# A change to a kernel

A Trainium2 kernel in Tile. Each change is traced through the code before it is run; then its result is given, and at the end why.

## The inputs

From the reference program:

~~~python
kernel_name = 'mk_adj_resnorm_d4_adj_256_1f9602'
~~~

The reference program's inputs, by name, type and shape:

~~~text
x: float32 [4096, 256]
adj: float32 [4096, 4096]
L0_gnn_W: float32 [512, 256]
L0_gnn_b: float32 [256]
L1_gnn_W1: float32 [64, 256]
L1_gnn_W2: float32 [64, 64]
L1_gnn_W3: float32 [64, 256]
L1_gnn_U1: float32 [2, 256, 256]
L1_gnn_U2: float32 [2, 256, 256]
L1_gnn_ln_g: float32 [256]
L1_gnn_ln_b: float32 [256]
L2_gnn_weight: float32 [513, 256]
L2_gnn_bias: float32 [256]
L3_gnn_W: float32 [256, 256]
L3_gnn_b: float32 [256]
~~~

## The kernel

This version passes the check below.

~~~python
import math
from contextlib import ExitStack
import numpy as np
import concourse.bass as bass
import concourse.tile as tile
from concourse import mybir
from concourse.masks import make_identity
from concourse._compat import with_exitstack
F32 = mybir.dt.float32
I32 = mybir.dt.int32
U8 = mybir.dt.uint8
F32R = mybir.dt.float32r
AF = mybir.ActivationFunctionType
ALU = mybir.AluOpType
AX = mybir.AxisListType
PSUM = bass.MemoryType.PSUM
DRAM = bass.MemoryType.DRAM
P = 128
D = 256
DA = 64
STEPS = 2
TOP_P = 0.9
LN_EPS = 1e-5
UPPER = -4096
BITS_HI = 0x3F800001
ALL_BITS = 30
NG = 16
PROBES = 5
LATER = 4
MATCHES_LATER = 3
MATCHES = 1
PAD = 8 * MATCHES_LATER
AIM = 0.65
TINY = 1e-18
@with_exitstack
def gnn_stack(ctx, tc, x, adjt, adjn, w0, b0, w1, w2t, w3t, u1t, u2t, ln_g, ln_b, w2, b2, w3, b3, out):
    nc = tc.nc
    N = x.shape[0]
    NT = N // P
    LC = min(512, N)
    NLC = N // LC
    JP = min(8, NT)
    NJP = NT // JP
    J0 = min(4, NT)
    BITS_LO = int(np.array(0.09 / N, np.float32).view(np.int32))
    const = ctx.enter_context(tc.tile_pool(name="const", bufs=1))
    xpool = ctx.enter_context(tc.tile_pool(name="xpool", bufs=1))
    hpool = ctx.enter_context(tc.tile_pool(name="hpool", bufs=1))
    work = ctx.enter_context(tc.tile_pool(name="work", bufs=2))
    dram = ctx.enter_context(tc.tile_pool(name="dram", bufs=1, space=DRAM))
    ps_two = ctx.enter_context(tc.tile_pool(name="ps_two", bufs=1, space=PSUM))
    ps_acc = ctx.enter_context(tc.tile_pool(name="ps_acc", bufs=1, space=PSUM))
    ps_tr = ctx.enter_context(tc.tile_pool(name="ps_tr", bufs=2, space=PSUM))
    ps_lg = ctx.enter_context(tc.tile_pool(name="ps_lg", bufs=2, space=PSUM))
    mm_bank = ps_two.tile([P, 2, D], F32, name="mm_bank")
    acc_bank = ps_two.tile([P, 2, D], F32, name="acc_bank")
    turns = {"mm": 0, "acc": 0}
    def half(bank):
        turns[bank] ^= 1
        return (mm_bank if bank == "mm" else acc_bank)[:, turns[bank], :]
    keys = ExitStack()
    kS = keys.enter_context(tc.tile_pool(name="keys", bufs=1)).tile([P, N], F32R, name="kS")
    ident = const.tile([P, P], F32, name="ident")
    make_identity(nc, ident)
    ones_col = const.tile([P, 1], F32, name="ones_col")
    nc.vector.memset(ones_col, 1.0)
    mhalf = const.tile([P, 1], F32, name="mhalf")
    nc.vector.memset(mhalf, -0.5)
    rs = const.tile([P, NT], F32, name="rs")
    dinv = const.tile([P, NT], F32, name="dinv")
    nef = const.tile([P, NT], F32, name="nef")
    wq_sb = const.tile([P, 2, 2 * DA], F32, name="wq_sb")
    w3t_sb = const.tile([P, 2, 2 * DA], F32, name="w3t_sb")
    x1_d = dram.tile([N, D], F32, name="x1_d")
    x2_d = dram.tile([N + LATER * P, D], F32, name="x2_d")
    x3_d = dram.tile([N, D], F32, name="x3_d")
    xa_d = dram.tile([N, D], F32, name="xa_d")
    xf1_d = dram.tile([N, D], F32, name="xf1_d")
    k_d = dram.tile([P, N], F32, name="k_d")
    xf_d = dram.tile([N, D], F32, name="xf_d")
    list_d = dram.tile([(LATER + 1) * P, 1], I32, name="list_d")
    h_d = dram.tile([N, D], F32, name="h_d")
    def rows(t, it):
        return t[it * P : (it + 1) * P, :]
    def all_rows(t):
        return t.rearrange("(t p) d -> p t d", p=P)
    def load_w(pool, src, name):
        t = pool.tile([P, src.shape[0] // P, src.shape[1]], F32, name=name)
        nc.scalar.dma_start(t, src.rearrange("(c p) o -> p c o", p=P))
        return t
    def load_bcast(pool, src, name):
        t = pool.tile([P, src.shape[0]], F32, name=name)
        nc.scalar.dma_start(t, src[None, :].to_broadcast([P, src.shape[0]]))
        return t
    def adj_piece(pool, src, it, c, tag, jp=JP, bufs=4):
        t = pool.tile([P, jp, P], F32R, tag=tag, name=f"{tag}_{it}_{c}", bufs=bufs)
        nc.gpsimd.dma_start(t, src[it, :, c * jp : (c + 1) * jp, :])
        return t
    def split(up, dst, src):
        nc.vector.tensor_scalar(up, src.bitcast(I32), UPPER, None, op0=ALU.bitwise_and)
        nc.scalar.copy(dst[:, :, :D], up.bitcast(F32))
        nc.vector.tensor_sub(dst[:, :, D:], src, up.bitcast(F32))
    def load_halves(scratch, src, queue):
        xh = hpool.tile([P, NT, 2 * D], F32R, tag="H", name="xh")
        W = J0 * D
        for c in range(NT // J0):
            s = slice(c * J0, (c + 1) * J0)
            t, up = (scratch[:, k * W : (k + 1) * W].rearrange("p (j d) -> p j d", d=D) for k in (c % 2, 2 + c % 2))
            queue.dma_start(t, all_rows(src)[:, s, :])
            split(up.bitcast(I32), xh[:, s, :], t)
        return xh
    def adj_matmul(pool, acc, it, halves, jp, each=None):
        for c in range(NT // jp):
            a = adj_piece(pool, adjt, it, c, "adjt", jp)
            for j in range(jp):
                jt = c * jp + j
                nc.tensor.matmul(acc, a[:, j, :], halves(jt), start=(jt == 0), stop=(jt == NT - 1))
            if each is not None:
                each(c, a)
    def transposed(*srcs):
        n = 2 * len(srcs)
        ps = ps_tr.tile([P, 4, P], F32, tag="tr", name="tr")
        for s, src in enumerate(srcs):
            for c in range(2):
                nc.tensor.transpose(ps[:, 2 * s + c, :], src[:, c * P : (c + 1) * P], ident)
        t = work.tile([P, 4, P], F32, tag="xt", name="xt")
        nc.scalar.copy(t[:, :n, :], ps[:, :n, :])
        return t
    def ln_stats(t):
        st = work.tile([P, 6], F32, tag="bn6", name="bn6")
        nc.vector.bn_stats(st, t)
        mv = work.tile([P, 2], F32, tag="bn2", name="bn2")
        nc.vector.bn_aggr(mv, st)
        ve = work.tile([P, 1], F32, tag="ve", name="ve")
        nc.vector.tensor_scalar(ve, mv[:, 1:2], LN_EPS, None, op0=ALU.add)
        r = work.tile([P, 1], F32, tag="rstd", name="rstd")
        nc.gpsimd.tensor_tensor(r, ve, mhalf, op=ALU.pow)
        return mv, r
    def ln_apply(dst, t, stats):
        mv, r = stats
        nc.vector.tensor_scalar(dst, t, mv[:, 0:1], r, op0=ALU.subtract, op1=ALU.mult)
    def upper(ps):
        up = work.tile([P, P], I32, tag="upk", name="upk")
        nc.vector.tensor_scalar(up, ps.bitcast(I32), UPPER, None, op0=ALU.bitwise_and)
        return up.bitcast(F32)
    def make_keys(xt, dst):
        ps = half("mm")
        for c in range(2):
            nc.tensor.matmul(ps[:, :P], w3t_sb[:, c, :], xt[:, c, :], start=(c == 0), stop=(c == 1))
        up = upper(ps[:, :P])
        nc.scalar.copy(dst[:DA, :], up[:DA, :])
        nc.vector.tensor_sub(dst[DA:, :], ps[DA:, :P], up[DA:, :])
    with tc.tile_pool(name="l0", bufs=1) as l0, tc.tile_pool(name="l0w", bufs=2) as l0w:
        x0h = load_halves(l0.tile([P, 4 * J0 * D], F32, name="scratch"), x, nc.scalar)
        w0_sb = load_w(l0, w0, "w0_sb")
        b0_sb = load_bcast(l0, b0, "b0_sb")
        w1_sb = l0.tile([DA, D], F32, name="w1_sb")
        nc.scalar.dma_start(w1_sb, w1)
        w2t_sb = l0.tile([DA, DA], F32, name="w2t_sb")
        nc.scalar.dma_start(w2t_sb, w2t)
        for c in range(2):
            ps = half("mm")
            nc.tensor.matmul(ps[:, :DA], w1_sb[:, c * P : (c + 1) * P], w2t_sb, start=True, stop=True)
            for h in range(2):
                nc.scalar.copy(wq_sb[:, c, h * DA : (h + 1) * DA], ps[:, :DA])
        for h in range(2):
            nc.scalar.dma_start(w3t_sb[:, :, h * DA : (h + 1) * DA], w3t.rearrange("(c p) o -> p c o", p=P))
        x1 = xpool.tile([P, NT, D], F32, tag="X", name="x1")
        def l0_main(it):
            acc = ps_acc.tile([P, 512], F32, tag=("acc", "nef")[it % 2], name="acc")
            sums = l0w.tile([P, P, NJP], F32, tag="sums", name="sums")
            ds = l0w.tile([P, P], F32, tag="ds", name="ds")
            def partial(c, a):
                nc.vector.tensor_reduce(sums[:, :, c], a.bitcast(F32).rearrange("p j i -> p i j"), axis=AX.X, op=ALU.add)
            adj_matmul(l0w, acc, it, lambda jt: x0h[:, jt, :], JP, partial)
            nc.vector.tensor_reduce(ds, sums, axis=AX.X, op=ALU.add)
            return acc, ds
        def l0_end(it, acc, ds):
            pd = half("acc")
            nc.tensor.matmul(pd[:, 0:1], ds, ones_col, start=True, stop=True)
            deg = pd[:, 0:1]
            rd = work.tile([P, 1], F32, tag="rdeg", name="rdeg")
            nc.vector.tensor_scalar(rd, deg, 1.0, None, op0=ALU.max)
            nc.vector.reciprocal(rd, rd)
            d1 = work.tile([P, 1], F32, tag="deg1", name="deg1")
            nc.vector.tensor_scalar(d1, deg, 1.0, None, op0=ALU.add)
            nc.vector.reciprocal(rs[:, it : it + 1], d1)
            nc.gpsimd.tensor_tensor(dinv[:, it : it + 1], d1, mhalf, op=ALU.pow)
            agg = l0w.tile([P, D], F32, tag="agg", name="agg")
            nc.scalar.activation(agg, acc[:, :D], AF.Copy, scale=rd)
            nc.vector.scalar_tensor_tensor(agg, acc[:, D:], rd, agg, op0=ALU.mult, op1=ALU.add)
            xi = l0w.tile([P, D], F32, tag="x0i", name="x0i")
            nc.scalar.dma_start(xi, rows(x, it))
            xt = transposed(xi, agg)
            ps = half("mm")
            for c in range(4):
                nc.tensor.matmul(ps, xt[:, c, :], w0_sb[:, c, :], start=(c == 0), stop=(c == 3))
            t = l0w.tile([P, D], F32, tag="t", name="t")
            nc.vector.tensor_add(t, ps, b0_sb)
            nc.vector.scalar_tensor_tensor(t, t, 0.0, xi, op0=ALU.max, op1=ALU.add)
            ln_apply(x1[:, it, :], t, ln_stats(t))
            nc.sync.dma_start(rows(x1_d, it), x1[:, it, :])
            make_keys(transposed(x1[:, it, :]), kS[:, it * P : (it + 1) * P])
        run = None
        for it in range(NT):
            new = l0_main(it)
            if run is not None:
                l0_end(it - 1, *run)
            run = new
        l0_end(NT - 1, *run)
    with tc.tile_pool(name="l1", bufs=1) as l1, tc.tile_pool(name="l1w", bufs=2) as l1w:
        g_sb = load_bcast(l1, ln_g, "g_sb")
        lb_sb = load_bcast(l1, ln_b, "lb_sb")
        cur = {}
        ones_sq = l1.tile([P, P], F32, name="ones_sq")
        nc.vector.memset(ones_sq, 1.0)
        before = l1.tile([P, P], F32, name="before")
        nc.gpsimd.affine_select(before, ones_sq, pattern=[[1, P]], compare_op=ALU.is_gt, fill=0.0, base=0,
                                channel_multiplier=-1)
        ident_r = l1.tile([P, P], F32R, name="ident_r")
        nc.vector.tensor_copy(ident_r, ident)
        upto = l1.tile([P, PAD], F32, name="upto")
        nc.gpsimd.iota(upto, pattern=[[1, PAD]], base=0, channel_multiplier=0, allow_small_or_imprecise_dtypes=True)
        spare = l1.tile([P, 1], F32, name="spare")
        nc.gpsimd.iota(spare, pattern=[[0, 1]], base=LATER * P, channel_multiplier=1, allow_small_or_imprecise_dtypes=True)
        spare0 = l1.tile([P, 1], F32, name="spare0")
        nc.vector.memset(spare0, 0.0)
        blank = l1.tile([P, LATER], I32, name="blank")
        nc.gpsimd.iota(blank, pattern=[[P, LATER]], base=N, channel_multiplier=1)
        nc.sync.dma_start(list_d[: LATER * P, :].rearrange("(k p) o -> p (k o)", p=P), blank)
        def load_u(n):
            for name, src in (("u1", u1t), ("u2", u2t)):
                t = l1.tile([P, 2, D], F32, tag=name, name=name)
                nc.scalar.dma_start(t, src[n].rearrange("(c p) o -> p c o", p=P))
                cur[name] = t
        def query(xi):
            xt = transposed(xi)
            ps = half("mm")
            for c in range(2):
                nc.tensor.matmul(ps[:, :P], wq_sb[:, c, :], xt[:, c, :], start=(c == 0), stop=(c == 1))
            up = upper(ps[:, :P])
            q = [work.tile([P, P], F32R, tag=f"q{k}", name=f"q{k}") for k in range(2)]
            nc.scalar.copy(q[0], up)
            nc.vector.tensor_sub(q[1], ps[:, :P], up)
            return q
        def logits_chunk(l, q, c):
            s = slice(c * LC, (c + 1) * LC)
            pl = ps_lg.tile([P, 512], F32, tag="lg", name="lg")
            for k in range(2):
                nc.tensor.matmul(pl[:, :LC], q[k], kS[:, s], start=(k == 0), stop=(k == 1))
            nc.scalar.copy(l[:, s], pl[:, :LC])
        def new_logits():
            l = l1w.tile([P, N + PAD], F32, tag="e", name="e", bufs=3)
            nc.vector.memset(l[:, N:], -1.0)
            return l
        def small(tag, w=1, dt=F32, bufs=2):
            return work.tile([P, w], dt, tag=tag, name=tag, bufs=bufs)
        GW = max(N // NG, 8)
        ngr = N // GW
        def groups(src, dst, ngr=ngr):
            for g in range(ngr):
                nc.vector.max(dst[:, 8 * g : 8 * g + 8], src[:, g * GW : (g + 1) * GW])
        def exp_rows(st):
            e = st["e"][:, :N]
            st["z"] = z = small("z")
            nc.scalar.activation(e, e, AF.Exp, bias=st["m"], scale=1.0, accum_out=z)
            st["thr"] = small("thr")
            nc.vector.tensor_scalar(st["thr"], z, TOP_P, None, op0=ALU.mult)
        def peak_groups(st):
            st["cand"] = cand = small("cand", 8 * ngr)
            groups(st["e"], cand)
            st["m"] = m = small("m")
            nc.vector.tensor_reduce(m, cand, axis=AX.X, op=ALU.max)
            nc.vector.tensor_scalar(m, m, -1.0, None, op0=ALU.mult)
            st["base"] = None
        def peak(st):
            st["m"] = m = small("m")
            nc.vector.tensor_reduce(m, st["e"][:, :N], axis=AX.X, op=ALU.max)
            nc.vector.tensor_scalar(m, m, -1.0, None, op0=ALU.mult)
        def bracket(st):
            e, thr = st["e"][:, :N], st["thr"]
            lo, hi, pr = small("lo", 2, I32), small("hi", 2, I32), small("pr", 2, I32)
            mass = {id(t): t[:, 1:2].bitcast(F32) for t in (lo, hi, pr)}
            junk = l1.tile([P, N], U8, tag="s", name="junk")
            nc.vector.memset(lo[:, 0:1], BITS_LO)
            nc.vector.tensor_copy(mass[id(lo)], st["z"])
            nc.vector.memset(hi[:, 0:1], BITS_HI)
            nc.vector.memset(mass[id(hi)], 0.0)
            for k in range(PROBES):
                if k == 0:
                    nc.vector.memset(pr[:, 0:1], (BITS_LO + BITS_HI) // 2)
                else:
                    a, b, c = small("pa"), small("pb"), small("pc")
                    nc.vector.tensor_sub(a, mass[id(hi)], thr)
                    nc.vector.tensor_sub(b, mass[id(lo)], mass[id(hi)])
                    nc.vector.tensor_sub(c, lo[:, 0:1], hi[:, 0:1])
                    nc.vector.reciprocal(b, b)
                    nc.vector.scalar_tensor_tensor(a, a, -AIM, b, op0=ALU.mult, op1=ALU.mult)
                    nc.vector.tensor_scalar(a, a, 0.05, None, op0=ALU.max)
                    nc.vector.scalar_tensor_tensor(a, a, 0.95, c, op0=ALU.min, op1=ALU.mult)
                    nc.vector.tensor_add(pr[:, 0:1], a, hi[:, 0:1])
                nc.vector.scalar_tensor_tensor(junk, e, pr[:, 0:1].bitcast(F32), e, op0=ALU.is_ge, op1=ALU.mult,
                                               accum_out=mass[id(pr)])
                f = small("pf", 1, I32)
                nc.vector.tensor_tensor(f, mass[id(pr)], thr, op=ALU.is_ge)
                nc.vector.copy_predicated(lo, f.to_broadcast([P, 2]), pr)
                f = small("pf", 1, I32)
                nc.vector.tensor_tensor(f, mass[id(pr)], thr, op=ALU.is_lt)
                nc.vector.copy_predicated(hi, f.to_broadcast([P, 2]), pr)
            st["base"] = mass[id(hi)]
            st["cand"] = cand = small("cand", 8 * ngr)
            for c in range(NQ):
                part = l1.tile([P, QW], F32, tag="s", name="part")
                q = slice(c * QW, (c + 1) * QW)
                nc.vector.scalar_tensor_tensor(part, e[:, q], hi[:, 0:1].bitcast(F32), e[:, q], op0=ALU.is_lt, op1=ALU.mult)
                groups(part, cand[:, c * 8 * ngr // NQ : (c + 1) * 8 * ngr // NQ], ngr // NQ)
        def pick(st, rounds):
            cand, thr, base = st["cand"], st["thr"], st["base"]
            W = 8 * rounds
            top = small("top", W + 1)
            nc.vector.tensor_reduce(top[:, W:], cand.rearrange("p (g k) -> p g k", k=8)[:, :, 7], axis=AX.X, op=ALU.max)
            for r in range(rounds):
                t8 = top[:, 8 * r : 8 * r + 8]
                nc.vector.max(t8, cand)
                if r + 1 < rounds:
                    nc.vector.match_replace(cand, t8, cand, -3e38)
            cs = small("cs", W + 1)
            if base is None:
                nc.vector.memset(cs[:, 0:1], 0.0)
                te = small("te", W + 1)
                nc.scalar.activation(te, top, AF.Exp, bias=st["m"], scale=1.0)
            else:
                nc.vector.tensor_copy(cs[:, 0:1], base)
                te = top
            nc.vector.memset(cs[:, W:], 3e38)
            nc.vector.tensor_tensor_scan(cs[:, 1:W], te[:, : W - 1], te[:, : W - 1], cs[:, 0:1], op0=ALU.add, op1=ALU.max)
            under, part = small("under", W), small("part", W)
            count = small("count")
            nc.vector.tensor_scalar(under, cs[:, :W], thr, 0.0, op0=ALU.is_lt, op1=ALU.add, accum_out=count)
            nc.vector.scalar_tensor_tensor(part, cs[:, 1:], thr, under, op0=ALU.is_ge, op1=ALU.mult)
            st["t"] = t = small("t_thr")
            nc.vector.scalar_tensor_tensor(part, part, 1.0, te[:, :W], op0=ALU.mult, op1=ALU.mult, accum_out=t)
            st["left"] = left = small("left")
            nc.vector.tensor_scalar(part, te[:, :W], t, 0.0, op0=ALU.is_ge, op1=ALU.add, accum_out=left)
            nc.vector.tensor_sub(left, left, count)
            st["bad"] = bad = small("bad")
            nc.vector.tensor_tensor(bad, te[:, W - 1 : W], te[:, W:], op=ALU.max)
            nc.vector.tensor_tensor(bad, bad, t, op=ALU.is_ge)
            most = 8.0 * (MATCHES if base is None else MATCHES_LATER)
            nc.vector.scalar_tensor_tensor(bad, left, most, bad, op0=ALU.is_gt, op1=ALU.max)
        def flag(st):
            pb = half("mm")
            if st.get("later") is None:
                nc.tensor.matmul(pb[:1, 0:1], st["bad"], ones_col, start=True, stop=True)
            else:
                nc.tensor.matmul(pb[:, 0:1], ones_sq, st["bad"], start=True, stop=True)
                nc.tensor.matmul(pb[:, 1:2], before, st["bad"], start=True, stop=True)
            st["bad_ps"] = pb
        def bit_by_bit(st):
            e, thr, t = st["e"][:, :N], st["thr"], st["t"]
            h, fl, room = small("mass"), small("flip", 1, I32), small("room")
            s = l1.tile([P, N], U8, tag="s", name="s")
            ti = t.bitcast(I32)
            nc.vector.memset(ti, 1 << (ALL_BITS - 1))
            for b in range(ALL_BITS - 1, -1, -1):
                nc.vector.scalar_tensor_tensor(s, e, t, e, op0=ALU.is_ge, op1=ALU.mult, accum_out=h)
                nc.vector.tensor_scalar(fl, h, thr, float(1 << b), op0=ALU.is_lt, op1=ALU.mult)
                nc.vector.scalar_tensor_tensor(ti, fl, (1 << b) >> 1, ti, op0=ALU.bitwise_or, op1=ALU.bitwise_xor)
            nc.vector.scalar_tensor_tensor(s, e, t, e, op0=ALU.is_gt, op1=ALU.mult, accum_out=h)
            nc.vector.tensor_sub(room, h, thr)
            nc.vector.reciprocal(h, t)
            nc.vector.tensor_mul(room, room, h)
            nc.vector.tensor_scalar(s, e, t, 0.0, op0=ALU.is_equal, op1=ALU.add, accum_out=h)
            nc.vector.tensor_add(room, room, h)
            nc.vector.tensor_scalar(room, room, -TINY, None, op0=ALU.mult)
            for c in range(NQ):
                eh = e[:, c * QW : (c + 1) * QW]
                s = l1.tile([P, QW], F32, tag="s", name="s")
                nc.vector.tensor_scalar(s, eh, t, TINY, op0=ALU.is_equal, op1=ALU.mult)
                nc.vector.tensor_tensor_scan(s, s, ones_col.to_broadcast([P, QW]), room, op0=ALU.add, op1=ALU.min)
                nc.vector.tensor_copy(room, s[:, QW - 1 :])
                nc.vector.scalar_tensor_tensor(s, eh, t, s, op0=ALU.subtract, op1=ALU.add)
                nc.vector.scalar_tensor_tensor(eh, s, 0.0, eh, op0=ALU.is_gt, op1=ALU.mult)
            nc.vector.memset(t, 1e-37)
            nc.vector.memset(st["left"], 0.0)
        def settle(st):
            e, t, left = st["e"], st["t"], st["left"]
            later = st.get("later")
            pb = st["bad_ps"]
            nb = work.tile([1, 1], I32, tag="nbad", name="nbad")
            if later is None:
                nc.vector.tensor_copy(nb, pb[:1, :1])
            else:
                sofar = small("sofar")
                nc.vector.tensor_add(sofar, later["base"], pb[:, 0:1])
                nc.vector.tensor_scalar(nb, sofar[:1, :1], float(LATER * P), None, op0=ALU.is_gt)
                slot = small("slot")
                nc.vector.tensor_add(slot, later["base"], pb[:, 1:2])
            v = nc.vector.value_load(nb[0:1, 0:1])
            with tc.If(v > 0):
                bit_by_bit(st)
                if later is not None:
                    nc.vector.memset(st["bad"], 0.0)
                    nc.vector.tensor_copy(sofar, later["base"])
            if later is not None:
                it = later["tile"]
                at, ids = small("at", 1, I32), small("ids", 1, I32)
                nc.vector.tensor_scalar(ids, spare, float((it - LATER) * P), None, op0=ALU.add)
                nc.vector.tensor_sub(slot, slot, spare)
                nc.vector.scalar_tensor_tensor(at, slot, st["bad"], spare, op0=ALU.mult, op1=ALU.add)
                later["base"] = sofar
                nc.gpsimd.indirect_dma_start(
                    out=list_d, out_offset=bass.IndirectOffsetOnAxis(ap=at[:, 0:1], axis=0),
                    in_=ids, in_offset=None)
            M = 8 * (MATCHES if st["base"] is None else MATCHES_LATER)
            go, no, match = small("go", PAD)[:, :M], small("no", PAD)[:, :M], small("match", PAD)[:, :M]
            nc.vector.tensor_scalar(go, upto[:, :M], left, None, op0=ALU.is_lt)
            nc.vector.tensor_scalar(no, go, -1.0, None, op0=ALU.add)
            nc.vector.scalar_tensor_tensor(match, go, t, no, op0=ALU.mult, op1=ALU.add)
            for k in range(0, M, 8):
                nc.vector.match_replace(st["e"], match[:, k : k + 8], st["e"], 0.0)
            kq = small("kq", NQ)
            for c in range(NQ):
                q = slice(c * QW, (c + 1) * QW)
                nc.vector.scalar_tensor_tensor(e[:, q], e[:, q], t, e[:, q], op0=ALU.is_ge, op1=ALU.mult,
                                               accum_out=kq[:, c : c + 1])
            kept = small("kept")
            nc.vector.tensor_reduce(kept, kq, axis=AX.X, op=ALU.add)
            nc.vector.tensor_scalar(kept, kept, 1e-12, None, op0=ALU.max)
            st["sc"] = sc = small("sc")
            nc.vector.reciprocal(sc, kept)
        NQ = 4
        QW = N // NQ
        def pieces(n, st, nxt, ops):
            G = LC // P
            i = None
            if st is not None:
                i = st["tile"]
                e = st["e"]
                acc_a = half("acc")
                if i is not None:
                    acc_r = ps_acc.tile([P, 512], F32, tag="acc", name="acc_r", bufs=1)
                    if n == 0:
                        pn = ps_acc.tile([P, 512], F32, tag="nef", name="nef_ps", bufs=1)
            ats, adjs = {}, {}
            def turn(g):
                ps = ps_tr.tile([P, 4, P], F32, tag="tr", name="at_ps")
                for j in range(G):
                    nc.tensor.transpose(ps[:, j, :], e[:, (g * G + j) * P : (g * G + j + 1) * P], ident)
                ats[g] = l1w.tile([P, 4, P], F32, tag="at", name="at")
                nc.scalar.copy(ats[g][:, :G, :], ps[:, :G, :])
            if st is not None:
                turn(0)
            for g in range(NLC):
                if nxt is not None:
                    logits_chunk(nxt["e"], nxt["q"], g)
                if st is not None:
                    if g + 1 < NLC:
                        turn(g + 1)
                    for j in range(G):
                        jt = g * G + j
                        nc.tensor.matmul(acc_a, ats[g][:, j, :], cur["xa"][:, jt, :], start=(jt == 0),
                                         stop=(jt == NT - 1))
                    if i is not None:
                        adjs[g] = adj_piece(l1w, adjt, i, g, "adjq", G, 3)
                        for j in range(G):
                            jt = g * G + j
                            nc.tensor.matmul(acc_r, adjs[g][:, j, :], cur["xf"][:, jt, :], start=(jt == 0), stop=False)
                        if g + 1 == NLC:
                            nc.tensor.matmul(acc_r, ident_r, cur["xf"][:, i, :], start=False, stop=True)
                        if n == 0:
                            for k in range(0, G, 2):
                                b = adj_piece(l1w, adjn, i, (g * G + k) // 2, "adjn", 2, 2)
                                for j in range(2):
                                    jt = g * G + k + j
                                    nc.tensor.matmul(pn[:, :P], adjs[g][:, k + j, :], b[:, j, :], start=(jt == 0),
                                                     stop=(jt == NT - 1))
                for f in ops.get(g, ()):
                    f()
            if st is None:
                return
            xa_new = work.tile([P, D], F32, tag="xa_new", name="xa_new")
            nc.scalar.activation(xa_new, acc_a, AF.Copy, scale=st["sc"])
            if i is None:
                xf_new = gathered(xf_d, st, "xf_new")
            else:
                xf_new = work.tile([P, D], F32, tag="xf_new", name="xf_new", bufs=1)
                nc.scalar.activation(xf_new, acc_r[:, :D], AF.Copy, scale=rs[:, i : i + 1])
                nc.vector.scalar_tensor_tensor(xf_new, acc_r[:, D:], rs[:, i : i + 1], xf_new, op0=ALU.mult, op1=ALU.add)
                if n == 0:
                    junk = l1.tile([P, P], F32, tag="s", name="junk")
                    nc.vector.scalar_tensor_tensor(junk, pn[:, :P], 1.0, ident, op0=ALU.mult, op1=ALU.mult,
                                                   accum_out=nef[:, i : i + 1])
                nc.sync.dma_start(rows(xf1_d if n + 1 < STEPS else xf_d, i), xf_new)
                if n + 1 < STEPS:
                    nc.sync.dma_start(rows(xa_d, i), xa_new)
            st["new"] = xf_new, xa_new
        def gathered(src, st, tag):
            t = work.tile([P, D], F32, tag=tag, name=tag, bufs=1)
            nc.gpsimd.indirect_dma_start(
                out=t, out_offset=None, in_=src, in_offset=bass.IndirectOffsetOnAxis(ap=st["from"][:, 0:1], axis=0))
            return t
        def mix(n, st, xf_new, xa_new):
            xt = transposed(xf_new, xa_new)
            i = st["tile"]
            if n == 0:
                res = cur["xa"][:, i, :]
            elif i is None:
                res = gathered(h_d, st, "res")
            else:
                res = work.tile([P, D], F32, tag="res", name="res", bufs=1)
                nc.sync.dma_start(res, rows(h_d, i))
            ps = half("mm")
            for c in range(4):
                u = cur["u1" if c < 2 else "u2"]
                nc.tensor.matmul(ps, xt[:, c, :], u[:, c % 2, :], start=(c == 0), stop=(c == 3))
            h = work.tile([P, D], F32, tag="h", name="h")
            nc.vector.tensor_add(h, ps, res)
            if n + 1 < STEPS:
                nc.sync.dma_start(rows(h_d, i), h)
                kt = work.tile([P, P], F32R, tag="kt", name="kt", bufs=1)
                make_keys(xt[:, 2:4, :], kt)
                nc.sync.dma_start(k_d[:, i * P : (i + 1) * P], kt.bitcast(F32))
            return h
        def after(n, st):
            i = st["tile"]
            def s1():
                st["h"] = mix(n, st, *st["new"])
                if n + 1 == STEPS:
                    if i is None:
                        st["x1"] = gathered(x1_d, st, "x1r")
                    else:
                        st["x1"] = work.tile([P, D], F32, tag="x1r", name="x1r", bufs=1)
                        nc.sync.dma_start(st["x1"], rows(x1_d, i))
            def s2():
                h = st["h"]
                ln_apply(h, h, ln_stats(h))
                nc.vector.tensor_mul(h, h, g_sb)
                nc.vector.tensor_add(h, h, lb_sb)
                nc.vector.tensor_add(h, h, st["x1"])
                ln_apply(h, h, ln_stats(h))
                if i is None:
                    nc.gpsimd.indirect_dma_start(
                        out=x2_d, out_offset=bass.IndirectOffsetOnAxis(ap=st["to"][:, 0:1], axis=0), in_=h, in_offset=None)
                else:
                    nc.sync.dma_start(rows(x2_d, i), h)
            return [s1] if n + 1 < STEPS else [s1, s2]
        def put_off(k):
            st = {"tile": None}
            st["to"] = to = small("to", 1, I32, LATER)
            nc.sync.dma_start(to, list_d[k * P : (k + 1) * P, :])
            st["from"] = fr = small("from", 1, I32, LATER)
            nc.vector.tensor_scalar(fr, to, float(N - 1), None, op0=ALU.min)
            st["q"] = query(gathered(xa_d, st, "res"))
            st["e"] = new_logits()
            return st
        def run_step(n):
            last_step = n + 1 == STEPS
            later = {"base": spare0} if last_step else None
            tiles = {}
            last = []
            end = NT + 1 + LATER if last_step else NT
            for i in range(-2, end):
                st = tiles.pop(i, None)
                cd = tiles.get(i + 1)
                nxt = None
                if i + 2 < NT:
                    nxt = {"tile": i + 2, "q": query(cur["xa"][:, i + 2, :]), "e": new_logits()}
                    if last_step:
                        nxt["later"] = later
                elif NT < i + 2 < end:
                    nxt = put_off(i + 2 - NT - 1)
                if nxt is not None:
                    tiles[i + 2] = nxt
                ops = {}
                def at(g, f, *args):
                    ops.setdefault(g, []).append(lambda: f(*args))
                for g, f in zip((1, 2), last):
                    at(g, f)
                if cd is not None and cd["tile"] is not None:
                    if later is not None:
                        later["tile"] = cd["tile"]
                    peak_groups(cd)
                    at(1, exp_rows, cd)
                    at(2, pick, cd, 8 if last_step else 6)
                    at(4, flag, cd)
                    at(5, settle, cd)
                    pieces(n, st, nxt, ops)
                else:
                    if cd is not None:
                        bracket(cd)
                    pieces(n, st, nxt, ops)
                    if cd is not None:
                        pick(cd, 8)
                        flag(cd)
                if nxt is not None and nxt["tile"] is None:
                    peak(nxt)
                    exp_rows(nxt)
                if cd is not None and cd["tile"] is None:
                    settle(cd)
                last = after(n, st) if st is not None else []
            for f in last:
                f()
        cur["xa"] = x1
        cur["xf"] = load_halves(new_logits(), x1_d, nc.sync)
        for n in range(STEPS):
            if n:
                cur["xa"] = xa = xpool.tile([P, NT, D], F32, tag="X", name="xa")
                for c in range(NJP):
                    s = slice(c * JP, (c + 1) * JP)
                    nc.scalar.dma_start(xa[:, s, :], all_rows(xa_d)[:, s, :])
                for c in range(NLC):
                    nc.gpsimd.dma_start(kS[:, c * LC : (c + 1) * LC], k_d[:, c * LC : (c + 1) * LC])
                cur["xf"] = load_halves(new_logits(), xf1_d, nc.sync)
            load_u(n)
            run_step(n)
    keys.close()
    with tc.tile_pool(name="l23", bufs=1) as l23:
        w2_sb = load_w(l23, w2[: 2 * D, :], "w2_sb")
        w2e_sb = load_bcast(l23, w2[2 * D, :], "w2e_sb")
        b2_sb = load_bcast(l23, b2, "b2_sb")
        w3_sb = load_w(l23, w3, "w3_sb")
        b3_sb = load_bcast(l23, b3, "b3_sb")
        x2h = load_halves(l23.tile([P, 4 * J0 * D], F32, name="scratch"), x2_d[:N, :], nc.sync)
        yh = [pool.tile([P, NT // 2, 2 * D], F32R, tag="X", name=f"yh{k}") for k, pool in enumerate((xpool, l23))]
        dinv2 = l23.tile([P, NT], F32, name="dinv2")
        nc.vector.tensor_mul(dinv2, dinv, dinv)
        def main(it, halves):
            acc = ps_acc.tile([P, 512], F32, tag=("acc", "nef")[it % 2], name="acc")
            adj_matmul(l23, acc, it, halves, JP)
            return acc
        def l2_end(it, acc):
            nn = l23.tile([P, D], F32, tag="agg", name="agg", bufs=2)
            nc.scalar.copy(nn, acc[:, :D])
            nc.vector.tensor_add(nn, nn, acc[:, D:])
            xi = l23.tile([P, D], F32, tag="res", name="x2i", bufs=2)
            nc.sync.dma_start(xi, rows(x2_d, it))
            xt = transposed(xi, nn)
            ps = half("mm")
            for c in range(4):
                nc.tensor.matmul(ps, xt[:, c, :], w2_sb[:, c, :], start=(c == 0), stop=(c == 3))
            nc.vector.tensor_add(xi, xi, b2_sb)
            t = l23.tile([P, D], F32, tag="t", name="t", bufs=2)
            nc.vector.scalar_tensor_tensor(t, w2e_sb, nef[:, it : it + 1], ps, op0=ALU.mult, op1=ALU.add)
            nc.vector.tensor_add(t, t, xi)
            x3 = l23.tile([P, D], F32, tag="h", name="x3", bufs=2)
            ln_apply(x3, t, ln_stats(t))
            nc.sync.dma_start(rows(x3_d, it), x3)
            y = l23.tile([P, 1, D], F32, tag="y", name="y", bufs=2)
            nc.vector.tensor_scalar(y[:, 0, :], x3, dinv[:, it : it + 1], None, op0=ALU.mult)
            up = l23.tile([P, 1, D], I32, tag="up", name="up", bufs=2)
            split(up, yh[2 * it // NT][:, it % (NT // 2), None, :], y)
        def l3_end(it, acc):
            x3 = l23.tile([P, D], F32, tag="res", name="x3i", bufs=2)
            nc.sync.dma_start(x3, rows(x3_d, it))
            a = l23.tile([P, D], F32, tag="agg", name="agg", bufs=2)
            nc.scalar.activation(a, acc[:, :D], AF.Copy, scale=dinv[:, it : it + 1])
            nc.vector.scalar_tensor_tensor(a, acc[:, D:], dinv[:, it : it + 1], a, op0=ALU.mult, op1=ALU.add)
            nc.vector.scalar_tensor_tensor(a, x3, dinv2[:, it : it + 1], a, op0=ALU.mult, op1=ALU.add)
            xt = transposed(a)
            ps = half("mm")
            for c in range(2):
                nc.tensor.matmul(ps, xt[:, c, :], w3_sb[:, c, :], start=(c == 0), stop=(c == 1))
            t = l23.tile([P, D], F32, tag="t", name="t", bufs=2)
            nc.vector.tensor_add(t, ps, b3_sb)
            nc.vector.scalar_tensor_tensor(t, t, 0.0, x3, op0=ALU.max, op1=ALU.add)
            o = l23.tile([P, D], F32, tag="h", name="o", bufs=2)
            ln_apply(o, t, ln_stats(t))
            nc.sync.dma_start(rows(out, it), o)
        for halves, end in ((lambda jt: x2h[:, jt, :], l2_end), (lambda jt: yh[2 * jt // NT][:, jt % (NT // 2), :], l3_end)):
            acc = None
            for it in range(NT):
                new = main(it, halves)
                if acc is not None:
                    end(it - 1, acc)
                acc = new
            end(NT - 1, acc)
def kernel(x, adj, L0_gnn_W, L0_gnn_b, L1_gnn_W1, L1_gnn_W2, L1_gnn_W3, L1_gnn_U1, L1_gnn_U2,
           L1_gnn_ln_g, L1_gnn_ln_b, L2_gnn_weight, L2_gnn_bias, L3_gnn_W, L3_gnn_b):
    import concourse.bacc as bacc
    from concourse.bass_utils import run_bass_kernel_spmd
    x = np.asarray(x)[::-1]
    adj = np.asarray(adj)[::-1, ::-1]
    n = adj.shape[0]
    blocks = adj.reshape(n // P, P, n // P, P)
    ins = {
        "x": x,
        "adjt": blocks.transpose(0, 3, 2, 1),
        "adjn": blocks.transpose(2, 1, 0, 3),
        "w0": L0_gnn_W,
        "b0": L0_gnn_b,
        "w1": L1_gnn_W1,
        "w2t": np.asarray(L1_gnn_W2).T,
        "w3t": np.asarray(L1_gnn_W3).T,
        "u1t": np.asarray(L1_gnn_U1).transpose(0, 2, 1),
        "u2t": np.asarray(L1_gnn_U2).transpose(0, 2, 1),
        "ln_g": L1_gnn_ln_g,
        "ln_b": L1_gnn_ln_b,
        "w2": L2_gnn_weight,
        "b2": L2_gnn_bias,
        "w3": L3_gnn_W,
        "b3": L3_gnn_b,
    }
    nc = bacc.Bacc("TRN2", target_bir_lowering=False, num_devices=1)
    arrays, args = {}, []
    for name, a in ins.items():
        a = np.ascontiguousarray(a)
        arrays[f"in_{name}"] = a
        args.append(nc.dram_tensor(f"in_{name}", a.shape, mybir.dt.from_np(a.dtype), kind="ExternalInput").ap())
    out = nc.dram_tensor("out", (n, D), F32, kind="ExternalOutput").ap()
    with tile.TileContext(nc) as tc:
        gnn_stack(tc, *args, out)
    r = run_bass_kernel_spmd(nc, [arrays], core_ids=[0])
    return r.results[0]["out"][::-1]
~~~

## The check

Each version is built for the chip and then run in the instruction-level simulator with its race detector on. The run must end, and the outputs must be finite and agree with the reference within bounds. A version can fail by a data race, a semaphore race, a deadlock, NaN or inf, wrong values, a read of memory that it has not written, or a refusal by the build. The simulator fills memory that was never written with NaN and refuses most reads of bytes that still belong to an earlier tile. Tile gives a tile its slot at its first write; tiles of one tag take their slots in the order in which the code first writes them, while other ready work may be reordered; a deadlock over slots is found when the kernel is built.

## Change 1, to the kernel above

~~~diff
--- before.py
+++ after.py
@@ -168,16 +168,21 @@
         x1 = xpool.tile([P, NT, D], F32, tag="X", name="x1")
         def l0_main(it):
             acc = ps_acc.tile([P, 512], F32, tag=("acc", "nef")[it % 2], name="acc")
-            sums = l0w.tile([P, P, NJP], F32, tag="sums", name="sums")
-            ds = l0w.tile([P, P], F32, tag="ds", name="ds")
+            W = J0 * P
+            sums = l0w.tile([P, W], F32, tag="sums", name="sums")
             def partial(c, a):
-                nc.vector.tensor_reduce(sums[:, :, c], a.bitcast(F32).rearrange("p j i -> p i j"), axis=AX.X, op=ALU.add)
+                a = a.bitcast(F32).rearrange("p j i -> p (j i)")
+                for k in range(0, JP * P, W):
+                    if c == 0 and k == W:
+                        nc.vector.tensor_add(sums, a[:, :W], a[:, W : 2 * W])
+                    elif c > 0:
+                        nc.vector.tensor_add(sums, sums, a[:, k : k + W])
             adj_matmul(l0w, acc, it, lambda jt: x0h[:, jt, :], JP, partial)
-            nc.vector.tensor_reduce(ds, sums, axis=AX.X, op=ALU.add)
-            return acc, ds
-        def l0_end(it, acc, ds):
+            return acc, sums
+        def l0_end(it, acc, sums):
             pd = half("acc")
-            nc.tensor.matmul(pd[:, 0:1], ds, ones_col, start=True, stop=True)
+            for j in range(J0):
+                nc.tensor.matmul(pd[:, 0:1], sums[:, j * P : (j + 1) * P], ones_col, start=(j == 0), stop=(j == J0 - 1))
             deg = pd[:, 0:1]
             rd = work.tile([P, 1], F32, tag="rdeg", name="rdeg")
             nc.vector.tensor_scalar(rd, deg, 1.0, None, op0=ALU.max)
@@ -208,10 +213,10 @@
                 l0_end(it - 1, *run)
             run = new
         l0_end(NT - 1, *run)
-    with tc.tile_pool(name="l1", bufs=1) as l1, tc.tile_pool(name="l1w", bufs=2) as l1w:
+    with tc.tile_pool(name="l1", bufs=1) as l1:
         g_sb = load_bcast(l1, ln_g, "g_sb")
         lb_sb = load_bcast(l1, ln_b, "lb_sb")
-        cur = {}
+        cur = {"late": False}
         ones_sq = l1.tile([P, P], F32, name="ones_sq")
         nc.vector.memset(ones_sq, 1.0)
         before = l1.tile([P, P], F32, name="before")
@@ -249,11 +254,12 @@
             for k in range(2):
                 nc.tensor.matmul(pl[:, :LC], q[k], kS[:, s], start=(k == 0), stop=(k == 1))
             nc.scalar.copy(l[:, s], pl[:, :LC])
-        def new_logits():
-            l = l1w.tile([P, N + PAD], F32, tag="e", name="e", bufs=3)
+        def logits_in(l):
             nc.vector.memset(l[:, N:], -1.0)
             return l
         def small(tag, w=1, dt=F32, bufs=2):
+            if cur["late"]:
+                return cur["lw"].tile([P, w], dt, tag=tag, name=f"{tag}_l", bufs=2 if w == 1 else 1)
             return work.tile([P, w], dt, tag=tag, name=tag, bufs=bufs)
         GW = max(N // NG, 8)
         ngr = N // GW
@@ -307,6 +313,7 @@
                 f = small("pf", 1, I32)
                 nc.vector.tensor_tensor(f, mass[id(pr)], thr, op=ALU.is_lt)
                 nc.vector.copy_predicated(hi, f.to_broadcast([P, 2]), pr)
+                yield
             st["base"] = mass[id(hi)]
             st["cand"] = cand = small("cand", 8 * ngr)
             for c in range(NQ):
@@ -314,6 +321,7 @@
                 q = slice(c * QW, (c + 1) * QW)
                 nc.vector.scalar_tensor_tensor(part, e[:, q], hi[:, 0:1].bitcast(F32), e[:, q], op0=ALU.is_lt, op1=ALU.mult)
                 groups(part, cand[:, c * 8 * ngr // NQ : (c + 1) * 8 * ngr // NQ], ngr // NQ)
+                yield
         def pick(st, rounds):
             cand, thr, base = st["cand"], st["thr"], st["base"]
             W = 8 * rounds
@@ -387,7 +395,7 @@
             e, t, left = st["e"], st["t"], st["left"]
             later = st.get("later")
             pb = st["bad_ps"]
-            nb = work.tile([1, 1], I32, tag="nbad", name="nbad")
+            nb = small("nbad", 1, I32)[:1, :]
             if later is None:
                 nc.vector.tensor_copy(nb, pb[:1, :1])
             else:
@@ -419,6 +427,7 @@
             nc.vector.scalar_tensor_tensor(match, go, t, no, op0=ALU.mult, op1=ALU.add)
             for k in range(0, M, 8):
                 nc.vector.match_replace(st["e"], match[:, k : k + 8], st["e"], 0.0)
+                yield
             kq = small("kq", NQ)
             for c in range(NQ):
                 q = slice(c * QW, (c + 1) * QW)
@@ -447,7 +456,7 @@
                 ps = ps_tr.tile([P, 4, P], F32, tag="tr", name="at_ps")
                 for j in range(G):
                     nc.tensor.transpose(ps[:, j, :], e[:, (g * G + j) * P : (g * G + j + 1) * P], ident)
-                ats[g] = l1w.tile([P, 4, P], F32, tag="at", name="at")
+                ats[g] = cur["w"].tile([P, 4, P], F32, tag="at", name="at")
                 nc.scalar.copy(ats[g][:, :G, :], ps[:, :G, :])
             if st is not None:
                 turn(0)
@@ -462,7 +471,7 @@
                         nc.tensor.matmul(acc_a, ats[g][:, j, :], cur["xa"][:, jt, :], start=(jt == 0),
                                          stop=(jt == NT - 1))
                     if i is not None:
-                        adjs[g] = adj_piece(l1w, adjt, i, g, "adjq", G, 3)
+                        adjs[g] = adj_piece(cur["w"], adjt, i, g, "adjq", G, 3)
                         for j in range(G):
                             jt = g * G + j
                             nc.tensor.matmul(acc_r, adjs[g][:, j, :], cur["xf"][:, jt, :], start=(jt == 0), stop=False)
@@ -470,7 +479,7 @@
                             nc.tensor.matmul(acc_r, ident_r, cur["xf"][:, i, :], start=False, stop=True)
                         if n == 0:
                             for k in range(0, G, 2):
-                                b = adj_piece(l1w, adjn, i, (g * G + k) // 2, "adjn", 2, 2)
+                                b = adj_piece(cur["w"], adjn, i, (g * G + k) // 2, "adjn", 2, 2)
                                 for j in range(2):
                                     jt = g * G + k + j
                                     nc.tensor.matmul(pn[:, :P], adjs[g][:, k + j, :], b[:, j, :], start=(jt == 0),
@@ -479,7 +488,7 @@
                     f()
             if st is None:
                 return
-            xa_new = work.tile([P, D], F32, tag="xa_new", name="xa_new")
+            xa_new = work.tile([P, D], F32, tag="xa_new", name="xa_new", bufs=1)
             nc.scalar.activation(xa_new, acc_a, AF.Copy, scale=st["sc"])
             if i is None:
                 xf_new = gathered(xf_d, st, "xf_new")
@@ -545,75 +554,109 @@
                 else:
                     nc.sync.dma_start(rows(x2_d, i), h)
             return [s1] if n + 1 < STEPS else [s1, s2]
-        def put_off(k):
-            st = {"tile": None}
-            st["to"] = to = small("to", 1, I32, LATER)
+        def put_off(k, e, later):
+            st = {"tile": None, "e": logits_in(e)}
+            base = work.tile([P, 1], F32, tag="base", name="base", bufs=2)
+            nc.vector.tensor_scalar(base, later["base"], float((k + 1) * P), None, op0=ALU.max)
+            later["base"] = base
+            st["to"] = to = small("to", 1, I32)
             nc.sync.dma_start(to, list_d[k * P : (k + 1) * P, :])
-            st["from"] = fr = small("from", 1, I32, LATER)
+            st["from"] = fr = small("from", 1, I32)
             nc.vector.tensor_scalar(fr, to, float(N - 1), None, op0=ALU.min)
-            st["q"] = query(gathered(xa_d, st, "res"))
-            st["e"] = new_logits()
-            return st
-        def run_step(n):
+            q = query(gathered(xa_d, st, "res"))
+            for c in range(NLC):
+                logits_chunk(e, q, c)
+            yield st
+            peak(st)
+            exp_rows(st)
+            yield
+            yield from bracket(st)
+            pick(st, 8)
+            flag(st)
+            yield
+            yield from settle(st)
+        def run_step(n, es):
             last_step = n + 1 == STEPS
-            later = {"base": spare0} if last_step else None
+            later = {"base": spare0}
             tiles = {}
             last = []
-            end = NT + 1 + LATER if last_step else NT
-            for i in range(-2, end):
+            jobs = []
+            def advance(job):
+                cur["late"] = True
+                st = next(job["stages"], "end")
+                cur["late"] = False
+                if st == "end":
+                    return True
+                if st is not None:
+                    job["st"] = st
+                return False
+            def finish(job, last):
+                while not advance(job):
+                    pass
+                ops = {}
+                for k, fs in enumerate(last):
+                    ops[k + 1] = fs
+                cur["late"] = True
+                pieces(n, job["st"], None, ops)
+                cur["late"] = False
+                return [[f] for f in after(n, job["st"])]
+            starts = {min((k + 1) * NT // LATER - 1, NT - 2): k for k in range(LATER)} if last_step else {}
+            for i in range(-2, NT):
                 st = tiles.pop(i, None)
                 cd = tiles.get(i + 1)
                 nxt = None
                 if i + 2 < NT:
-                    nxt = {"tile": i + 2, "q": query(cur["xa"][:, i + 2, :]), "e": new_logits()}
+                    nxt = {"tile": i + 2, "q": query(cur["xa"][:, i + 2, :]), "e": logits_in(es[i % 2])}
+                    tiles[i + 2] = nxt
                     if last_step:
                         nxt["later"] = later
-                elif NT < i + 2 < end:
-                    nxt = put_off(i + 2 - NT - 1)
-                if nxt is not None:
-                    tiles[i + 2] = nxt
                 ops = {}
                 def at(g, f, *args):
                     ops.setdefault(g, []).append(lambda: f(*args))
-                for g, f in zip((1, 2), last):
-                    at(g, f)
-                if cd is not None and cd["tile"] is not None:
-                    if later is not None:
-                        later["tile"] = cd["tile"]
+                for g, fs in zip((1, 2), last):
+                    for f in fs:
+                        at(g, f)
+                if cd is not None:
+                    later["tile"] = cd["tile"]
                     peak_groups(cd)
                     at(1, exp_rows, cd)
+                for job in jobs:
+                    at(1, advance, job)
+                if cd is not None:
                     at(2, pick, cd, 8 if last_step else 6)
                     at(4, flag, cd)
-                    at(5, settle, cd)
-                    pieces(n, st, nxt, ops)
+                    at(5, lambda cd: [None for _ in settle(cd)], cd)
+                for job in jobs:
+                    at(6, advance, job)
+                pieces(n, st, nxt, ops)
+                last = [[f] for f in after(n, st)] if st is not None else []
+                if i in starts:
+                    k = starts[i]
+                    if len(jobs) > (i == NT - 2):
+                        last = finish(jobs.pop(0), last)
+                    jobs.append({"stages": put_off(k, es[2] if k + 1 < LATER else es[NT % 2], later)})
+            for job in jobs:
+                last = finish(job, last)
+            for fs in last:
+                for f in fs:
+                    f()
+        for n in range(STEPS):
+            with tc.tile_pool(name=f"step{n}", bufs=2) as cur["w"], tc.tile_pool(name=f"late{n}", bufs=1) as cur["lw"]:
+                es = [cur["w"].tile([P, N + PAD], F32, tag=f"e{k}", name="e", bufs=1) for k in range(2 + (n + 1 == STEPS))]
+                if n == 0:
+                    cur["xa"] = x1
+                    src = x1_d
                 else:
-                    if cd is not None:
-                        bracket(cd)
-                    pieces(n, st, nxt, ops)
-                    if cd is not None:
-                        pick(cd, 8)
-                        flag(cd)
-                if nxt is not None and nxt["tile"] is None:
-                    peak(nxt)
-                    exp_rows(nxt)
-                if cd is not None and cd["tile"] is None:
-                    settle(cd)
-                last = after(n, st) if st is not None else []
-            for f in last:
-                f()
-        cur["xa"] = x1
-        cur["xf"] = load_halves(new_logits(), x1_d, nc.sync)
-        for n in range(STEPS):
-            if n:
-                cur["xa"] = xa = xpool.tile([P, NT, D], F32, tag="X", name="xa")
-                for c in range(NJP):
-                    s = slice(c * JP, (c + 1) * JP)
-                    nc.scalar.dma_start(xa[:, s, :], all_rows(xa_d)[:, s, :])
-                for c in range(NLC):
-                    nc.gpsimd.dma_start(kS[:, c * LC : (c + 1) * LC], k_d[:, c * LC : (c + 1) * LC])
-                cur["xf"] = load_halves(new_logits(), xf1_d, nc.sync)
-            load_u(n)
-            run_step(n)
+                    cur["xa"] = xa = xpool.tile([P, NT, D], F32, tag="X", name="xa")
+                    for c in range(NJP):
+                        s = slice(c * JP, (c + 1) * JP)
+                        nc.scalar.dma_start(xa[:, s, :], all_rows(xa_d)[:, s, :])
+                    for c in range(NLC):
+                        nc.gpsimd.dma_start(kS[:, c * LC : (c + 1) * LC], k_d[:, c * LC : (c + 1) * LC])
+                    src = xf1_d
+                cur["xf"] = load_halves(es[1], src, nc.sync)
+                load_u(n)
+                run_step(n, es)
     keys.close()
     with tc.tile_pool(name="l23", bufs=1) as l23:
         w2_sb = load_w(l23, w2[: 2 * D, :], "w2_sb")
~~~

### Trace

1. Hunks in order.
 - `l0_main`/`l0_end`: `sums` becomes `[P, W]`, `ds` goes, and the degree is a four-matmul group in `acc_bank`.
 - The `l1w` pool goes; `cur["w"]` and `cur["lw"]` are opened per step.
 - `new_logits` becomes `logits_in` on fixed buffers `es`.
 - `small` takes late tiles from `cur["lw"]`, two slots at width 1 and one otherwise.
 - `bracket` and `settle` become generators.
 - `nb` comes through `small`.
 - `at`, `adjq` and `adjn` move to `cur["w"]`; `xa_new` gets one slot.
 - `put_off` becomes a generator with a `base` tile.
 - `run_step` starts four jobs during the tile loop instead of after it.

2. Size. `load_halves` needs 4·J0·D = 4096 columns of a buffer with N + 24, so N is near 4096 or above. Worked with N = 4096: NT = 32, NLC = 8, QW = 1024.

3. Degree sums. W = 512 and JP·P = 1024. At c = 0, k = 0 does nothing and k = 512 writes `sums` from both halves of `a`. At c = 1..3 both halves are added. Every column is written before it is read. The matmuls over j = 0..3 contract the partitions with `ones_col`, start at j = 0 and stop at j = 3, so `deg` is the row sum. `acc_bank` serves nothing else in this phase, so no other start flag clears the bank's bits. Operands are fp32 in SBUF with output in PSUM. Closed.

4. Space. Step 0 has two `e` buffers instead of three, saving about 16 KiB. Step 1 keeps three, drops `adjn` (2 KiB) and one `xa_new` slot (1 KiB), and adds the late tiles: `cand` 512 B, `top`, `cs`, `under`, `part` near 288 B each, three at 96 B, and small ones, about 3 KiB. The bracket, `to` and `from` tiles leave `work`. Net growth is near zero. Closed.

5. `es` reuse. Tile i+2 takes `es[i % 2]`. At i = 8, `es[0]` is taken by tile 10 while st is tile 8, whose transposes also read `es[0]`. Does `logits_chunk(nxt, g)` overwrite columns before st is transposed? `turn(0)` precedes g = 0, and chunk g is written when `turn(g)` has already been emitted; `turn(g + 1)` follows. The memset touches only columns from N on. In code order each chunk is read first, and Tile orders the write after the read. Closed.

6. Job schedule. `starts` = {7: 0, 15: 1, 23: 2, 30: 3}. A job is advanced at g = 1 and g = 6. Its stages are query, exp, five probes, four parts, pick with flag, three matches and the end: 16 advances, or 8 iterations. Job 0 runs from i = 8 and `finish` is called at the end of i = 15. Jobs 2 and 3 overlap only at i = 31. Job 3 takes `es[0]`, whose tile 30 was consumed at i = 30. `to` and `from` have two slots, enough for the neighbouring jobs.

7. List order. Job 0 reads its list rows at i = 8, after tile 8 settled at i = 7. The `base` maximum moves later entries to 128 or beyond. Job 3 starts at i = 31, when tile 31 has settled. Unused entries hold the initial `blank`, `base=N`, written before the steps. Closed for `list_d`.

8. Flag held over a yield. Job 0's `flag(st)` is its 12th advance, i = 13 at g = 6; `settle` reads `pb` at its 13th, i = 14 at g = 1. In between, `query` and then `s1`'s `mix` each call `half("mm")`, and the second returns the same half. So `nb` receives an entry of `mix` instead of the count. Does this spoil values? A positive `nb` runs the exact `bit_by_bit`; another skips it, which matters only where a row is bad. This is a logic fault whose effect depends on data.

9. Tag "s", one slot. `junk` is first written by probe 0 (i = 9, g = 1) and is written until probe 4 (i = 11, g = 1). At i = 9, g = 5, `settle(cd)` has `bit_by_bit` inside the If, which takes another "s" tile. Does the If wait on probes that come later in code? It does need the slot that `junk` holds. The remaining probes depend only on the job's own `e`, `thr` and late tiles, not on the If, so as ready work they may be ordered ahead of the whole unit. A slot deadlock is therefore possible if the builder does not move them, but the printed lines do not force it.

10. What a job gathers. `xa_d` and `h_d` are written completely in step 0, and `x1_d` in the first layer. `xf_d` differs: `rows(xf1_d if n + 1 < STEPS else xf_d, i)` writes it in step 1 only, one tile per `pieces`. `finish` of job 0 reaches `xf_new = gathered(xf_d, st, "xf_new")` at the end of i = 15, with only tiles 0..15 written. Are all gathered rows among those?

11. Listed rows are: job 0's entries come from tiles up to 8. Unused entries are not. `blank` gives N + 128k + p, and `tensor_scalar(fr, to, float(N - 1), None, op0=ALU.min)` makes all of these N − 1 = 4095. That row belongs to tile 31, written only at i = 31. Any job 0 with fewer than 128 put-off rows reads a row of `xf_d` that nothing has written. Job 1, finished at i = 23, does the same. In the old order every put-off `pieces` came after tile 31, so row 4095 was there.

12. Does ordering repair it? The gather precedes the write of tile 31 in code, so Tile makes that write wait for the gather, never the reverse. The bytes are NaN fill; if the read passed, they would enter `xf_new`, then the transpose in `mix`. Those partitions would end in the spare rows of `x2_d` from N on, outside the output. The harm is therefore the read itself, not the final rows.

13. Other places. `xa_new` with one slot is read by `s1` at g = 1 before the next is made. `last` as a list of lists is unpacked in the loop, in `finish` and at the end. `sofar` and `base` have two slots and a chain of one reader each. These close.

14. Weighing. The early gather of `xf_d` row 4095 happens on every schedule unless a job's list is exactly full, which is improbable. The "s" slot deadlock would come at build time but depends on the scheduler's freedom around the If. The overwritten flag may stay harmless. The forecast is failure through a read of never-written `xf_d` rows by the jobs finished inside the tile loop.

Verdict before the run: it reads memory that it has not written, or goes out of bounds (chance of passing: 16 in 100).

### Result

The version produced NaN or inf.

~~~text
NonfiniteError: xf_d_107 has 3584 nan elements, 10.9375% of the runs that the gather moves
~~~

## Trying a fix

Steps 10 to 12 found this fault: 3584 NaN elements are 14 rows of 256 columns, and 14 of 128 rows is 10.9375% of one gather from `xf_d`, likely job 0's unused entries. The limit must become a row already written when the job finishes. Step 8's overwritten flag is mended too, by dropping the yield before `settle`.

~~~diff
--- before.py
+++ after.py
@@ -563,5 +563,6 @@
             nc.sync.dma_start(to, list_d[k * P : (k + 1) * P, :])
             st["from"] = fr = small("from", 1, I32)
-            nc.vector.tensor_scalar(fr, to, float(N - 1), None, op0=ALU.min)
+            seen = min((k + 1) * NT // LATER + 1, NT)
+            nc.vector.tensor_scalar(fr, to, float(seen * P - 1), None, op0=ALU.min)
             q = query(gathered(xa_d, st, "res"))
             for c in range(NLC):
@@ -574,5 +575,4 @@
             pick(st, 8)
             flag(st)
-            yield
             yield from settle(st)
         def run_step(n, es):
~~~

With NT = 32 the limits are rows 1151, 2175, 3199 and 4095. Each is the last row of the last tile listed for that job, so real entries keep their row and unused ones read a tile written before `finish`. The flag is now read before any other `half("mm")`. Jobs need one advance fewer, still drained by `finish`. Remaining risks are a slot or ordering fault hidden by the NaN; the build over slots already passed, and the moved If should not change that. Chance of passing: 82 in 100.

The patched version passed the check.

The passing run confirms that the new row limits close the unwritten gather; the patched version was not run on a chip. It cures the fault and keeps every early job. Dropping the `yield` before `settle` mends step 8 in the code, but no run tested that hunk alone; it gives up the pause between `flag` and `settle`. The limit repeats the arithmetic of `starts`, so a change of that schedule must change both.

## Why change 1 failed

The rule comes from the check's text: memory that was never written holds NaN, so each row that a gather moves has to be written before it, padding rows included. In the earlier kernel the put-off tiles ran their `pieces` after the last tile, so row N − 1 of `xf_d` was there.

A chip would read leftover bytes. Their results go to spare rows of `x2_d`, unless a NaN among them spreads through the transpose.

The trace in hindsight. The trace's cause was right; the check reported NaN at the gather, and the forecast's unwritten read is that same event. Steps 10 and 11 decided it and hold.

Step 13 is false in "a chain of one reader each": `later["base"]` is read for `sofar`, for `slot`, again in the `tc.If` copy, and by `put_off` for the next `base`.

Step 9's slot deadlock is settled: the version was built and ran. Step 8's overwritten flag half was a real fault that the first message did not show; the patched version removes it, yet its pass does not show what the overwrite would have done. Step 12's "not the final rows" was not shown: the run stopped at the gather, and whether a NaN in one row reaches other rows through the transpose in `mix` stays open. Step 14's "improbable" was a guess, borne out by the 14 of 128 gathered rows that were NaN; by steps 10 and 11 they all name the one unwritten row N − 1. Step 2 worked with N = 4096, which the input list gives for `x`; the message fixes only a gather of 128 rows of 256.

To carry over. When deferred work is moved ahead of the loop's end, check what its padding indices address after clamping, here row N − 1, and whether that row of each gathered buffer is already written by then.
